# A change to a kernel

A Trainium2 kernel in raw Bass. Each change is traced through the code before it is run; then its result is given, and at the end why.

## The inputs

From the reference program:

~~~python
kernel_name = 'mk_xattn_seq_d4_seqx_r8_778f7b'
~~~

The reference program's inputs, by name, type and shape:

~~~text
x: float32 [4, 256, 256]
ctx_2048: float32 [4, 256, 256]
mask_BxS2_ik0: int32 [4, 256]
mask_Bx1xSxS2_ff0: float32 [4, 1, 256, 256]
L0_xattn_ln1_scale: float32 [256]
L0_xattn_ln1_offset: float32 [256]
L0_xattn_wq1: float32 [256, 2048]
L0_xattn_bq1: float32 [2048]
L0_xattn_wk1: float32 [256, 2048]
L0_xattn_bk1: float32 [2048]
L0_xattn_wv1: float32 [256, 2048]
L0_xattn_bv1: float32 [2048]
L0_xattn_wo1: float32 [2048, 256]
L0_xattn_bo1: float32 [256]
L0_xattn_bias_k1: float32 [1, 1, 16, 128]
L0_xattn_bias_v1: float32 [1, 1, 16, 128]
L0_xattn_ln2_scale: float32 [256]
L0_xattn_ln2_offset: float32 [256]
L0_xattn_wq2: float32 [256, 2048]
L0_xattn_bq2: float32 [2048]
L0_xattn_wk2: float32 [256, 2048]
L0_xattn_bk2: float32 [2048]
L0_xattn_wv2: float32 [256, 2048]
L0_xattn_bv2: float32 [2048]
L0_xattn_wo2: float32 [2048, 256]
L0_xattn_bo2: float32 [256]
L0_xattn_bias_k2: float32 [1, 1, 16, 128]
L0_xattn_bias_v2: float32 [1, 1, 16, 128]
L0_xattn_ln_mlp_scale: float32 [256]
L0_xattn_ln_mlp_offset: float32 [256]
L0_xattn_w_fc1: float32 [256, 1024]
L0_xattn_b_fc1: float32 [1024]
L0_xattn_w_fc2: float32 [1024, 256]
L0_xattn_b_fc2: float32 [256]
L1_xattn_q_w: float32 [256, 256]
L1_xattn_q_b: float32 [256]
L1_xattn_kv_w: float32 [256, 512]
L1_xattn_kv_b: float32 [512]
L1_xattn_out_w: float32 [256, 256]
L1_xattn_out_b: float32 [256]
L1_xattn_postnorm_w: float32 [256]
L1_xattn_mlp_w1: float32 [256, 1024]
L1_xattn_mlp_b1: float32 [1024]
L1_xattn_mlp_w2: float32 [1024, 256]
L1_xattn_mlp_b2: float32 [256]
L2_xattn_Wq: float32 [256, 256]
L2_xattn_bq: float32 [256]
L2_xattn_Wk: float32 [256, 64]
L2_xattn_bk: float32 [64]
L2_xattn_Wv: float32 [256, 64]
L2_xattn_bv: float32 [64]
L2_xattn_Wo: float32 [256, 256]
L2_xattn_bo: float32 [256]
L2_xattn_gamma: float32 [256]
L2_xattn_beta: float32 [256]
L3_xattn_q_w: float32 [256, 256]
L3_xattn_q_b: float32 [256]
L3_xattn_kv_w: float32 [256, 512]
L3_xattn_kv_b: float32 [512]
L3_xattn_out_w: float32 [256, 256]
L3_xattn_out_b: float32 [256]
L3_xattn_postnorm_w: float32 [256]
L3_xattn_mlp_w1: float32 [256, 1024]
L3_xattn_mlp_b1: float32 [1024]
L3_xattn_mlp_w2: float32 [1024, 256]
L3_xattn_mlp_b2: float32 [256]
~~~

## The kernel

This version passes the check below. Parts that the changes do not touch are left out, as marked.

~~~python
from contextlib import ExitStack
import concourse.bass as bass
from concourse import mybir
P = 128
B = 4
S = 256
D = 256
T = B * S
TT = T // P
KT = D // P
QT = S // P
H0, K0 = 16, 128
E0 = H0 * K0
F = 1024
FT = F // P
LN_EPS0 = 1e-5
EPS = 1e-6
# ... lines 18 to 28 left out
class Core:
    def __init__(self, nc, ctx, ins):
# ... lines 31 to 33 left out
        self.cT = self.sb("ctxT", [P, KT, T])
        self.c_hi, self.c_lo = self.sb("c_hi", [P, KT, T], F32R), self.sb("c_lo", [P, KT, T], F32R)
        self.ident = self.sb("ident", [P, P])
        self.cols = self.sb("cols", [P, NCOLS])
        self.stats, self.mv = self.sb("stats", [P, TT, 6]), self.sb("mv", [P, TT, 2])
        self.base, self.power, self.rstd, self.shift = [self.sb(n, [P, TT]) for n in ("base", "power", "rstd", "shift")]
        self.maskrow = nc.dram_tensor("maskrow", (B, 2 * S), F32).ap()
        self.wq, self.wkv = self.sb("wq", [P, KT, D]), self.sb("wkv", [P, KT, 2 * D])
        self.bv_row = self.sb("bv_row", [P, 2 * D])
    def sb(self, name, shape, dt=F32):
        return self.ctx.enter_context(self.nc.sbuf_tensor(name, shape, dt))
    def stage(self, name, holds_others=False):
        return Stage(self, name, holds_others)
# ... lines 47 to 72 left out
        for raw, hi, _ in self.weight_parts():
            self.nc.scalar.activation(hi, raw, ACT.Copy).then_inc(sem, 1)
    def split_low(self, pool, sem):
        for n, (raw, hi, lo) in enumerate(self.weight_parts()):
            pool.wait_ge(sem, n + 1)
            self.nc.gpsimd.tensor_tensor(lo, raw, hi.bitcast(F32), ALU.subtract)
    def clear_used(self, pool):
        for handle in self.used:
            pool.sem_clear(handle)
class Stage:
    def __init__(self, core, name, holds_others):
        self.core, self.name, self.ctx, self.holds_others = core, name, ExitStack(), holds_others
        self.sems = []
# ... lines 86 to 93 left out
    def sb(self, name, shape, dt=F32):
        return self.ctx.enter_context(self.core.nc.sbuf_tensor(f"{self.name}_{name}", shape, dt))
    def psum(self, name, shape):
        return self.ctx.enter_context(self.core.nc.psum_tensor(f"{self.name}_{name}", shape, F32))
    def sem(self, name):
        self.sems.append(self.core.nc.alloc_semaphore(name=f"{self.name}_{name}"))
        return self.sems[-1]
    def slot_sems(self, name, count):
        return [self.sem(f"{name}{n}") for n in range(count)]
# ... lines 103 to 111 left out
def columns(core, name):
    at, count = PLACES[name]
    return core.cols[:, at:at + count]
# ... lines 115 to 128 left out
    core.nc.gpsimd.tensor_tensor(out=half_of(core.rstd, half), in0=half_of(core.base, half),
                                 in1=half_of(core.power, half), op=ALU.pow).then_inc(z.rstd_done, 1)
class LayerNorm:
    SEMS = ("stats_done", "mv_done", "base_done", "rstd_done", "shift_done", "normed_act", "normed_dve", "sc_done",
            "tile_turned", "hi_done", "flat_done", "flat_late", "lo_done")
    def __init__(self, st, core, ahead, scale, offset, factor, z):
        self.core, self.nc, self.ahead, self.z = core, core.nc, ahead, z
        self.scale, self.offset, self.factor = scale, offset, factor
        self.normed, self.flat = st.sb("normed", [P, TT, D]), st.sb("flat", [P, KT, T])
        self.sc = st.sb("sc", [P, 2 * KT])
        self.turned = st.psum("turned", [P, 4, 512])
        self.chunks = [(kt, slice(half * 512, (half + 1) * 512)) for half in range(2) for kt in range(KT)]
# ... lines 141 to 150 left out
        core = self.core
# ... lines 152 to 155 left out
        core = self.core
# ... lines 157 to 162 left out
        for kt in range(KT):
# ... lines 164 to 168 left out
        kt, _ = self.chunks[n]
        return self.nc.scalar.activation(out, self.turned[:, n, :], ACT.Identity, bias=self.sc[:, KT + kt:KT + kt + 1],
                                         scale=self.sc[:, kt:kt + 1])
    def high(self, act, n):
        kt, cols = self.chunks[n]
        act.wait_ge(self.z.sc_done, 2)
        act.wait_ge(self.z.tile_turned, n + 1)
        if n >= KT:
            act.wait_ge(self.z.flat_late, n - KT + 1)
        self.affine(self.ahead.h_hi[:, kt, cols], n).then_inc(self.z.hi_done, 1)
    def flat_early(self, act, n):
        kt, cols = self.chunks[n]
        self.affine(self.flat[:, kt, cols], n).then_inc(self.z.flat_done, 1)
    def flat_after(self, dve, n):
        kt, cols = self.chunks[n]
# ... lines 184 to 188 left out
        kt, cols = self.chunks[n]
# ... lines 190 to 204 left out
        z = type("Semaphores", (), {n: st.sem(n) for n in names})
        norm = LayerNorm(st, core, w, columns(core, "L0_xattn_ln1_scale"), columns(core, "L0_xattn_ln1_offset"),
                         float(K0) ** -0.5, z)
        front = FrontParts(st, core, w)
# ... lines 209 to 342 left out
def layer_norm(core, name, ahead, scale, offset, factor):
    nc = core.nc
    with core.stage(name) as st:
        names = LayerNorm.SEMS + Queries.SEMS + ("w_in0", "w_in1", "rows_in", "hi_split", "raw_hi")
        z = type("Semaphores", (), {n: st.sem(n) for n in names})
        norm = LayerNorm(st, core, ahead, scale, offset, factor, z)
        queries = Queries(core, ahead, norm.turned, z) if ahead.has_queries else None
        with nc.Block() as block:
            @block.sync
            def _(sp):
                ahead.prepare_sync(sp, z)
# ... lines 354 to 370 left out
            def _(pool):
                deviation(core, pool, 1, z, 0)
                core.clear_used(pool)
                if queries:
                    ahead.first_key_bias(pool, z)
                else:
                    ahead.prepare_pool(pool, z)
            @block.vector
            def _(dve):
# ... lines 380 to 397 left out
                if queries:
                    for g in range(2):
                        queries.low(dve, g)
            @block.tensor
            def _(pe):
                for half in range(2):
                    norm.turn(pe, half)
# ... lines 405 to 434 stand in the diff
        msq = st.sb("msq", [P, TT])
        normed = st.sb("normed", [P, TT, D])
        turned = st.psum("turned", [P, 4, 512])
        stats, mv, base, power, rstd = core.stats, core.mv, core.base, core.power, core.rstd
        stats_done, mv_done, msq_done, base_done, rstd_done = [
            st.sem(n) for n in ("stats_done", "mv_done", "msq_done", "base_done", "rstd_done")]
        normed_done, normed_late, tile_turned, hi_done = [
# ... lines 442 to 458 stand in the diff
                                         scale=scale[:, kt:kt + 1]).then_inc(hi_done, 1)
            @block.gpsimd
            def _(pool):
                core.clear_used(pool)
                for half in range(2):
# ... lines 464 to 470 stand in the diff
                    tiles = range(half * HT, (half + 1) * HT)
                    for t in tiles:
                        nc.vector.bn_stats(stats[:, t, :], src[:, t, :]).then_inc(stats_done, 1)
# ... lines 474 to 478 left out
                    nc.vector.tensor_tensor(half_of(msq, half), mean, mean, ALU.mult).then_inc(msq_done, 1)
                    dve.wait_ge(msq_done, half + 1)
                    nc.vector.scalar_tensor_tensor(out=half_of(base, half), in0=half_of(msq, half), scalar=eps,
                                                   in1=var, op0=ALU.add, op1=ALU.add).then_inc(base_done, 1)
                dve.wait_ge(rstd_done, 2)
# ... lines 484 to 489 stand in the diff
                                                   scalar=scale[:, kt:kt + 1], in1=ahead.h_hi[:, kt, cols].bitcast(F32),
# ... lines 491 to 496 stand in the diff
                        for i in range(HT):
                            mm = nc.tensor.transpose(turned[:, KT * half + kt, i * P:(i + 1) * P],
                                                     normed[:, HT * half + i, kt * P:(kt + 1) * P], ident[:])
                        mm.then_inc(tile_turned, 1)
# ... lines 501 to 512 left out
PW = 2 * K0
class Turns:
    PAIR, EVEN = 16, 6
    def __init__(self, follows):
        self.ahead, self.follows = 0, follows
    def groups(self, p, s):
# ... lines 519 to 526 left out
        before = len(self.users(p, 0)) if s else 0
# ... lines 528 to 539 left out
    def v_out(self, p):
# ... lines 541 to 543 left out
class CrossBuffers:
    def __init__(self, st, core):
        self.core, self.i = core, 1
# ... lines 547 to 550 left out
        self.k_hi, self.k_lo = st.sb("k_hi", [P, 2, B, NKP], F32R), st.sb("k_lo", [P, 2, B, NKP], F32R)
        self.v_hi, self.v_lo = [st.sb(n, [P, 2, TT, PW], F32R) for n in ("v_hi", "v_lo")]
        self.one = st.sb("one", [P, 1])
        self.vbias, self.bv_row = st.sb("vbias", [P, E0]), st.sb("bv_row", [P, E0])
        self.next_vbias, self.next_bv = st.sb("next_vbias", [P, PW]), st.sb("next_bv", [P, PW])
        self.bo_row = st.sb("bo_row", [P, D])
        self.q_hi, self.q_lo = st.sb("q_hi", [P, 2, T], F32R), st.sb("q_lo", [P, 2, T], F32R)
# ... lines 558 to 566 left out
        for row, src in ((self.next_vbias, "bias_v"), (self.next_bv, "bv")):
            sp.dma_start(row[:], self.rows_of(src, i)[:, 0:PW].broadcast_to([P, PW])).then_inc(sem, 16)
    def head_columns(self, dve, z):
        bq, bk, bv = (columns(self.core, f"L0_xattn_{v}{self.i}") for v in ("bq", "bk", "bias_v"))
# ... lines 571 to 580 left out
        for part, src in ((self.k_hi, self.bk_hi), (self.k_lo, self.bk_lo)):
# ... lines 582 to 585 left out
    def place(self, name, n, width):
        if isinstance(n, int) and n * width == E0:
            return self.core.ins[f"L0_xattn_{name}{self.i + 1}"][:, 0:width]
        return self.input(name)[:, bass.ds(n * width, width)]
# ... lines 590 to 602 left out
        for row, src in ((self.vbias, "bias_v"), (self.bv_row, "bv"), (self.bo_row, "bo")):
# ... lines 604 to 608 left out
    wo = ins[name % "wo"]
# ... lines 610 to 615 left out
        q_hi, q_lo, k_hi, k_lo, v_hi, v_lo = w.q_hi, w.q_lo, w.k_hi, w.k_lo, w.v_hi, w.v_lo
# ... lines 617 to 630 left out
        z = type("Semaphores", (), {n: st.sem(n) for n in sems})
# ... lines 632 to 708 left out
                def add_bias(tiles):
                    for t in tiles:
                        nc.gpsimd.tensor_tensor(core.x[:, t], core.x[:, t], w.bo_row[:], ALU.add).then_inc(z.bo_added, 1)
# ... lines 712 to 954 left out
    def __init__(self, st, core, w):
        self.core, self.nc, self.w = core, core.nc, w
        self.vb, self.v_sum = st.sb("vb", [P, PW]), st.sb("v_sum", [P, 4, 512])
        self.k_ps, self.v_ps = st.psum("k_ps", [P, 2, 512]), st.psum("v_ps", [P, 2, 512])
        names = ("k_done", "k_hi_done", "vb_set", "v_done", "v_summed", "v_hi_done")
        self.z = type("Semaphores", (), {n: st.sem(n) for n in names})
        self.bias_k = columns(core, "L0_xattn_bk1")[:, 0:1]
# ... lines 962 to 966 left out
    def keys(self, pe, g):
        w, core, cols = self.w, self.core, slice(g * 512, (g + 1) * 512)
        for kt in range(KT):
            mm = self.product(self.k_ps[:, g], (w.wqk_hi[:, 0, 1, kt], w.wqk_lo[:, 0, 1, kt]),
                              (core.c_hi[:, kt, cols], core.c_lo[:, kt, cols]), kt == 0, kt == KT - 1)
        mm.then_inc(self.z.k_done, 1)
# ... lines 973 to 987 left out
        w, core = self.w, self.core
# ... lines 989 to 1009 left out
        hi, lo = [x[:, 0, 2 * j:2 * j + 2].rearrange("p t d -> p (t d)") for x in (self.w.v_hi, self.w.v_lo)]
# ... lines 1011 to 1013 left out
    def __init__(self, core, w, banks, z):
        self.core, self.nc, self.w, self.banks, self.z = core, core.nc, w, banks, z
        self.bias = w.bias_cols[:, 0, 0:1]
    def cols(self, g):
        return slice(g * 512, (g + 1) * 512)
# ... lines 1019 to 1021 left out
        for kt in range(KT):
# ... lines 1023 to 1027 left out
    def high(self, act, g):
        act.wait_ge(self.z.cols_set, 3)
        act.wait_ge(self.z.q_done, g + 1)
        self.nc.scalar.activation(self.w.q_hi[:, 0, self.cols(g)], self.banks[:, g], ACT.Identity, bias=self.bias
                                  ).then_inc(self.z.q_hi_done, 1)
    def low(self, dve, g):
        dve.wait_ge(self.z.cols_set, 3)
        dve.wait_ge(self.z.q_hi_done, g + 1)
        self.nc.vector.scalar_tensor_tensor(out=self.w.q_lo[:, 0, self.cols(g)], in0=self.banks[:, g], scalar=self.bias,
                                            in1=self.w.q_hi[:, 0, self.cols(g)].bitcast(F32), op0=ALU.add,
                                            op1=ALU.subtract)
class MlpBuffers:
    has_queries = False
    def __init__(self, st, core, w1):
        self.core, self.w1 = core, w1
        self.h_hi, self.h_lo = st.sb("h_hi", [P, KT, T], F32R), st.sb("h_lo", [P, KT, T], F32R)
        self.w1_raw = st.sb("w1_raw", [P, 2, KT, F // 2])
        self.w1_hi, self.w1_lo = [st.sb(n, [P, 2, KT, F // 2], F32R) for n in ("w1_hi", "w1_lo")]
    def prepare_sync(self, sp, z):
        for half in range(2):
# ... lines 1048 to 1050 left out
        for half in halves:
# ... lines 1052 to 1054 left out
        for half in range(2):
# ... lines 1056 to 1058 left out
def mlp(core, name, w, b1, w2, b2, gelu, next_layer=None, out=None):
    nc, ins = core.nc, core.ins
    with core.stage(name) as st:
# ... lines 1062 to 1066 left out
        w2_in, b2_in, w2_hi_done, w2_lo_done, h_done, h_out, hi_done, lo_done, y_done, y_out, x_ready, stored = [
            st.sem(n) for n in ("w2_in", "b2_in", "w2_hi_done", "w2_lo_done", "h_done", "h_out", "hi_done", "lo_done",
                                "y_done", "y_out", "x_ready", "stored")]
        next_in, next_hi = st.sem("next_in"), st.sem("next_hi")
        def place(part, n):
            half, f = n // FT, n % FT
            return part[:, f, half * 512:(half + 1) * 512]
        with nc.Block() as block:
# ... lines 1075 to 1125 left out
            def _(act):
                for n in range(2 * FT):
# ... lines 1128 to 1132 left out
                    if 2 <= n < 6:
                        part = slice((n - 2) * FT // 4, (n - 1) * FT // 4)
# ... lines 1135 to 1139 left out
            def _(dve):
# ... lines 1141 to 1144 left out
                for n in range(2 * FT):
                    dve.wait_ge(h_out, n + 1)
                    nc.vector.tensor_copy(place(hid_hi, n), hid[:, n % 4]).then_inc(hi_done, 1)
# ... lines 1148 to 1151 left out
                    if 3 <= n < 3 + TT:
                        nc.vector.tensor_tensor(core.x[:, n - 3], core.x[:, n - 3], b2_row[:], ALU.add
                                                ).then_inc(x_ready, 1)
                trailing(2 * FT - 1)
                for t in range(TT):
# ... lines 1157 to 1169 stand in the diff
        self.layer, self.grouped = layer, layer == 2
        self.HD = 8 if self.grouped else 16
        self.NQ = 8 if self.grouped else 4
        self.quads = B * self.NQ
        self.NK = S if self.grouped else 2 * S
        self.NKT = self.NK // P
        self.W = 4 * self.HD
        self.scale = self.HD ** -0.5 if self.grouped else 1.0 / self.HD
        self.HALF, self.MASK_ROW, self.MAX_ROW = P // 2, 3 * self.HD, 3 * self.HD + 1
        self.UNIT, self.STACKED = 24 * 16, 12 * 16
class HeadParts:
    def __init__(self, st, name):
        self.q = [st.sb(f"{name}_q_{part}", [P, T], F32R) for part in ("hi", "lo")]
        self.k = [st.sb(f"{name}_k_{part}", [P, B, 2, S], F32R) for part in ("hi", "lo")]
    def load_head(self, c, eng, g, j, q_st, k_st, sem, kinds="kq"):
        a, half = divmod(j, 2)
# ... lines 1186 to 1195 left out
class SecondUnit:
    def __init__(self, core, c):
        self.q = core.nc.dram_tensor(f"q_second{c.layer}", (2, P // 2, T), F32).ap()
        self.k = core.nc.dram_tensor(f"k_second{c.layer}", (2, P // 2, B * c.NK), F32).ap()
    def store(self, eng, parts, sem):
        for part in range(2):
            eng.dma_start(self.k[part], parts.k[part][P // 2:P].bitcast(F32).rearrange("c b s t -> c (b s t)")
                          ).then_inc(sem, 16)
            eng.dma_start(self.q[part], parts.q[part][P // 2:P].bitcast(F32)).then_inc(sem, 16)
    def load(self, c, eng, is_k, dst, sem):
        stack = (self.k if is_k else self.q).rearrange("u (a s d) n -> u s d a n", s=2, d=c.HD)
        for half in range(2):
            for n in range(3):
                rows = slice(half * c.HALF + n * c.HD, half * c.HALF + (n + 1) * c.HD)
                part = ((0, 0, 1) if is_k else (1, 0, 0))[n]
                eng.dma_start(dst[rows].bitcast(F32).rearrange("d a b n -> d a (b n)"), stack[part, half]
                              ).then_inc(sem, 16)
def pair_projections(core, c, late, second_unit, q_st, k_st, v_st):
    nc, L = core.nc, c.layer
    with core.stage(f"p{L}") as st:
# ... lines 1216 to 1219 left out
        turned, qk_ps = st.psum("turned", [P, 4, 512]), st.psum("qk_ps", [P, 4, 512])
        names = ("tile_turned", "x_hi_done", "x_lo_done", "qk_done", "qk_hi", "qk_lo", "v_done", "v_out",
                 "ones_set", "rows_in", "first_in", "stored")
        z = type("Semaphores", (), {n: st.sem(n) for n in names})
        bq, bk = columns(core, f"L{L}_xattn_q_b"), columns(core, f"L{L}_xattn_kv_b")
        v_bias = core.bv_row[:].rearrange("p (o h d two) -> p o h d two", o=1, d=c.HD, two=2)[:, :, :, :, 1]
        chunks = [(kt, slice(half * 512, (half + 1) * 512)) for half in range(2) for kt in range(KT)]
        order = [(True, 0), (True, 1), (False, 0)]
        groups = [(is_k, m, src, half) for m in range(KT) for is_k, src in order for half in range(2)]
        first_k, first_q = 4, 6
        tiles = [(src, b) for src in range(2) for b in range(B)]
        def place(part, g):
            is_k, m, src, half = groups[g]
            if is_k:
                return blocks[m].k[part][:, 2 * half:2 * half + 2, src, :]
            return blocks[m].q[part][:, half * 512:(half + 1) * 512].rearrange("p (b t) -> p b t", t=S)
# ... lines 1236 to 1238 left out
        with nc.Block() as block:
            @block.gpsimd
            def _(pool):
                core.clear_used(pool)
                nc.gpsimd.memset(ones[:], 1.0).then_inc(z.ones_set, 1)
                nc.gpsimd.memset(v_st[:, :, :, :, c.HD:c.HD + 1], 1.0)
# ... lines 1245 to 1300 left out
            def _(act):
# ... lines 1302 to 1305 left out
                def high(g):
                    act.wait_ge(z.qk_done, g + 1)
                    nc.scalar.activation(place(0, g), qk_ps[:, g % 4].rearrange("p (b t) -> p b t", t=S),
                                         ACT.Identity, bias=bias(g)).then_inc(z.qk_hi, 1)
# ... lines 1310 to 1317 left out
            def _(dve):
# ... lines 1319 to 1322 left out
                for g in range(len(groups)):
                    dve.wait_ge(z.qk_hi, g + 1)
                    nc.vector.scalar_tensor_tensor(out=place(1, g),
                                                   in0=qk_ps[:, g % 4].rearrange("p (b t) -> p b t", t=S),
                                                   scalar=bias(g), in1=place(0, g).bitcast(F32),
                                                   op0=ALU.add, op1=ALU.subtract).then_inc(z.qk_lo, 1)
                for n, (src, b) in enumerate(tiles):
                    dve.wait_ge(z.v_done, n + 1)
                    nc.vector.tensor_tensor(v_st[:, b, QT * src:QT * src + QT, :, 0:c.HD],
                                            turned[:, n % 4].rearrange("p (j h d) -> p j h d", j=QT, d=c.HD),
                                            v_bias.broadcast_to([P, QT, D // c.HD, c.HD]), ALU.add
                                            ).then_inc(z.v_out, 1)
def load_keys(c, sp, k_stack, k_st, b, sem):
    for j in range(4):
        sp.dma_start(k_st[32 * j:32 * j + 3 * c.HD, b].bitcast(F32),
                     k_stack[:, :, :, b * S:(b + 1) * S].rearrange("g n d t -> (n d) g t")).then_inc(sem, 16)
def load_queries(c, sp, q_stack, q_st, b, gs, sem):
# ... lines 1340 to 1453 stand in the diff
    act_steps = steps("E0 E1 O0 E2 E3")
    dve_steps = steps("S0 S1 X0")
    def rounds(body):
# ... lines 1457 to 1459 left out
    with core.stage(f"s{L}") as st:
# ... lines 1461 to 1471 left out
                 "x_out")
        z = type("Semaphores", (), {n: st.sem(n) for n in names})
        batch_in = st.slot_sems("batch_in", B)
# ... lines 1475 to 1484 stand in the diff
                for i in range(c.quads):
                    for h in range(NH):
                        u = NH * i + h
# ... lines 1488 to 1509 left out
            def _(dve):
                def maxima(i, pair):
                    dve.wait_ge(z.s_done, 2 * i + pair + 1)
                    for h in range(2 * pair, 2 * pair + 2):
                        wait(dve, z.below_done, QT * (NH * (i - 2) + h + 1))
                        for qt in range(QT):
                            nc.vector.tensor_tensor_reduce(
                                out=masked[:, i % 2, h, qt], in0=s_ps[:, h, qt], in1=mask[:, i // NQ * QT + qt],
                                scale=1.0, scalar=-3.0e38, op0=ALU.add, op1=ALU.max,
# ... lines 1519 to 1587 left out
def pair_attention(core, c, late, second_unit, o_all, q_st, k_st, v_st):
    nc, L = core.nc, c.layer
    HD, NKT, HALF, NQ = c.HD, c.NKT, c.HALF, c.NQ
# ... lines 1591 to 1601 left out
    with core.stage(f"s{L}") as st:
# ... lines 1603 to 1611 left out
        z = type("Semaphores", (), {n: st.sem(n) for n in names})
# ... lines 1613 to 1615 left out
        slots = [(q_st[:, 0], k_st[:, 0]), (q_st[:, 1], k_st[:, 1]), (q_third, k_third)]
        with nc.Block() as block:
            @block.gpsimd
            def _(pool):
                core.clear_used(pool)
# ... lines 1621 to 1700 left out
            def _(pe):
# ... lines 1702 to 1728 left out
                def values(kt, i):
# ... lines 1730 to 1764 left out
def project_out(core, name, c, o_all, wo, bo, dst, next_layer=None):
    nc, ins = core.nc, core.ins
    with core.stage(name) as st:
        w_sb, b_row, oT = st.sb("w", [P, KT, D]), st.sb("b_row", [P, D]), st.sb("oT", [P, KT, T])
        t_ps, y_ps = st.psum("t_ps", [P, 4, 512]), st.psum("y_ps", [P, 4, 512])
        w_in, b_in, turned, t_out, x_ready, y_done, y_out = [
            st.sem(n) for n in ("w_in", "b_in", "turned", "t_out", "x_ready", "y_done", "y_out")]
        next_in, next_hi = st.sem("next_in"), st.sem("next_hi")
        per = P // c.W
        with nc.Block() as block:
# ... lines 1775 to 1792 stand in the diff
                    for kt in range(KT):
                        for n in range(4):
                            b, qt = 2 * half + n // QT, n % QT
                            mm = nc.tensor.transpose(t_ps[:, KT * half + kt, n * P:(n + 1) * P],
                                                     o_all[:, qt, b * c.NQ + kt * per:b * c.NQ + (kt + 1) * per]
                                                     .rearrange("p g w -> p (g w)"), core.ident[:])
                        mm.then_inc(turned, 1)
# ... lines 1800 to 1822 left out
def final_norm(core, name, gamma, beta):
    nc, ins = core.nc, core.ins
    with core.stage(name) as st:
# ... lines 1826 to 1831 left out
        with nc.Block() as block:
            @block.sync
            def _(sp):
                for row, src in ((g_row, gamma), (b_row, beta)):
                    sp.dma_start(row[:], ins[src].rearrange("(o n) -> o n", o=1).broadcast_to([P, D])
                                 ).then_inc(rows_in, 16)
            @block.gpsimd
            def _(pool):
                core.clear_used(pool)
                nc.gpsimd.memset(power[:], -0.5).then_inc(power_set, 1)
                pool.wait_ge(power_set, 1)
                pool.wait_ge(base_done, 1)
                nc.gpsimd.tensor_tensor(out=rstd[:], in0=base[:], in1=power[:], op=ALU.pow).then_inc(rstd_done, 1)
            @block.vector
            def _(dve):
# ... lines 1847 to 1851 left out
                dve.wait_ge(mv_done, TT)
                nc.vector.tensor_scalar(base[:], mv[:, :, 1], EPS, None, ALU.add).then_inc(base_done, 1)
                dve.wait_ge(rstd_done, 1)
                dve.wait_ge(rows_in, 32)
                for t in range(TT):
                    nc.vector.tensor_scalar(core.x[:, t], core.x[:, t], mv[:, t, 0:1], rstd[:, t:t + 1], ALU.subtract,
                                            ALU.mult).then_inc(x_norm, 1)
                for t in range(TT):
                    dve.wait_ge(x_norm, t + 1)
                    nc.vector.tensor_tensor(core.x[:, t], core.x[:, t], g_row[:], ALU.mult).then_inc(x_scaled, 1)
# ... lines 1862 to 1873 stand in the diff
        with core.stage(f"l{layer}", holds_others=True) as st:
            if c.grouped:
# ... lines 1876 to 1886 stand in the diff
                late = HeadParts(st, "late")
# ... lines 1888 to 1901 stand in the diff
        with core.stage("x", holds_others=True) as st:
            ahead = CrossBuffers(st, core)
            opening(core, ahead)
            cross_attention0(core, 1, ahead)
            ahead.i = 2
            layer_norm(core, "n02", ahead, columns(core, "L0_xattn_ln2_scale"), columns(core, "L0_xattn_ln2_offset"),
                       float(K0) ** -0.5)
            cross_attention0(core, 2, ahead)
        with core.stage("parts", holds_others=True) as st:
            core.hold_parts(st)
# ... lines 1912 to 1920 stand in the diff
    from concourse.bass_utils import run_bass_kernel_spmd
    nc = bacc.Bacc("TRN2", target_bir_lowering=False, num_devices=1)
    arrays, ins = {}, {}
    cols = np.zeros((P, NCOLS), np.float32)
# ... lines 1925 to 1932 left out
    for name, value in laid_out.items():
        a = np.ascontiguousarray(value)
        arrays[name] = a
        ins[name] = nc.dram_tensor(name, a.shape, mybir.dt.from_np(a.dtype), kind="ExternalInput").ap()
# ... lines 1937 to 1940 left out
~~~

## The check

Each version is built for the chip and then run in the instruction-level simulator with its race detector on. The run must end, and the outputs must be finite and agree with the reference within bounds. A version can fail by a data race, a semaphore race, a deadlock, NaN or inf, wrong values, a read of memory that it has not written, or a refusal by the build. The simulator fills memory that was never written with NaN and refuses most reads of bytes that still belong to an earlier tile.

## Change 1, to the kernel above

~~~diff
--- before.py
+++ after.py
@@ -405,30 +405,62 @@
                 if queries:
                     for g in range(2):
                         queries.products(pe, g)
-def turn(core, name, src, xT):
-    nc, ident = core.nc, core.ident
-    with core.stage(name) as st:
-        turned = st.psum("turned", [P, 4, 512])
-        tile_turned = st.sem("tile_turned")
-        chunks = [(kt, slice(half * 512, (half + 1) * 512)) for half in range(2) for kt in range(KT)]
-        with nc.Block() as block:
-            @block.gpsimd
-            def _(pool):
-                core.clear_used(pool)
-            @block.vector
-            def _(dve):
-                for n, (kt, cols) in enumerate(chunks):
-                    dve.wait_ge(tile_turned, n + 1)
-                    nc.vector.tensor_copy(xT[:, kt, cols], turned[:, n, :])
-            @block.tensor
-            def _(pe):
-                for half in range(2):
-                    for kt in range(KT):
-                        for i in range(4):
-                            mm = nc.tensor.transpose(turned[:, KT * half + kt, i * P:(i + 1) * P],
-                                                     src[:, 4 * half + i, kt * P:(kt + 1) * P], ident[:])
-                        mm.then_inc(tile_turned, 1)
-def rms_turn(core, name, src, ahead, eps, scale):
+class WideFront:
+    KW = 64
+    def __init__(self, st, core):
+        self.core, self.nc, self.c = core, core.nc, Small(2)
+        self.q_stack = core.nc.dram_tensor("q_stack2", (self.c.NQ, 4, 3, self.c.HD, T), F32).ap()
+        self.k_stack = core.nc.dram_tensor("k_stack2", (self.c.NQ, 3, self.c.HD, T), F32).ap()
+        self.v_tok = st.sb("v_tok", [P, TT, self.KW])
+        self.k_stored, self.q_late = st.sem("k_stored"), st.sem("q_late")
+class WideKeys:
+    def __init__(self, st, front):
+        self.front, self.core, self.nc = front, front.core, front.nc
+        KW = front.KW
+        self.f = st.sb("k_f", [KW, T])
+        self.hi, self.lo = st.sb("k_hi", [KW, T], F32R), st.sb("k_lo", [KW, T], F32R)
+        self.k_ps, self.v_ps = st.psum("k_ps", [P, 2, 512]), st.psum("v_ps", [P, TT, KW])
+        self.k_done, self.v_done, self.f_done, self.hi_done, self.lo_done = [
+            st.sem(n) for n in ("k_done", "v_done", "k_f_done", "k_hi_done", "k_lo_done")]
+        self.bias = columns(self.core, "L2_xattn_bk")[0:KW, 0:1]
+    def cols(self, half):
+        return slice(half * 512, (half + 1) * 512)
+    def keys(self, pe, half):
+        KW, core = self.front.KW, self.core
+        for kt in range(KT):
+            mm = self.nc.tensor.matmul(self.k_ps[0:KW, half], core.wkv[:, kt, 0:KW], core.cT[:, kt, self.cols(half)],
+                                       start=(kt == 0), stop=(kt == KT - 1))
+        mm.then_inc(self.k_done, 1)
+    def values(self, pe):
+        KW, core = self.front.KW, self.core
+        for t in range(TT):
+            for kt in range(KT):
+                mm = self.nc.tensor.matmul(self.v_ps[:, t], core.cT[:, kt, t * P:(t + 1) * P],
+                                           core.wkv[:, kt, KW:2 * KW], start=(kt == 0), stop=(kt == KT - 1))
+        mm.then_inc(self.v_done, 1)
+    def high(self, act, half):
+        cols = self.cols(half)
+        act.wait_ge(self.k_done, half + 1)
+        self.nc.scalar.activation(self.f[:, cols], self.k_ps[0:self.front.KW, half], ACT.Identity, bias=self.bias
+                                  ).then_inc(self.f_done, 1)
+        act.wait_ge(self.f_done, half + 1)
+        self.nc.scalar.activation(self.hi[:, cols], self.f[:, cols], ACT.Copy).then_inc(self.hi_done, 1)
+    def low(self, pool, half):
+        cols = self.cols(half)
+        pool.wait_ge(self.hi_done, half + 1)
+        self.nc.gpsimd.tensor_tensor(self.lo[:, cols], self.f[:, cols], self.hi[:, cols].bitcast(F32), ALU.subtract
+                                     ).then_inc(self.lo_done, 1)
+    def store(self, sp):
+        for part, (kept, slots) in enumerate(((self.hi, (0, 2)), (self.lo, (1,)))):
+            sp.wait_ge((self.hi_done, self.lo_done)[part], 2)
+            for n in slots:
+                sp.dma_start(self.front.k_stack[:, n], kept[:].bitcast(F32)).then_inc(self.front.k_stored, 16)
+    def add_bias(self, dve):
+        KW = self.front.KW
+        row = self.core.bv_row[:, 0:KW].rearrange("p (o w) -> p o w", o=1)
+        dve.wait_ge(self.v_done, 1)
+        self.nc.vector.tensor_tensor(self.front.v_tok[:], self.v_ps[:], row.broadcast_to([P, TT, KW]), ALU.add)
+def rms_turn(core, name, src, ahead, eps, scale, front=None):
     nc, ident = core.nc, core.ident
     HT = TT // 2
     with core.stage(name) as st:
@@ -442,17 +474,24 @@
             st.sem(n) for n in ("normed_done", "normed_late", "tile_turned", "hi_done")]
         z = type("Semaphores", (), {n: st.sem(n) for n in ("w_in0", "w_in1", "hi_split")})
         chunks = [(kt, slice(half * 512, (half + 1) * 512)) for half in range(2) for kt in range(KT)]
+        keys = WideKeys(st, front) if front else None
         with nc.Block() as block:
             @block.sync
             def _(sp):
                 ahead.prepare_sync(sp, z)
+                if keys:
+                    keys.store(sp)
             @block.scalar
             def _(act):
+                if keys:
+                    keys.high(act, 0)
                 ahead.prepare_scalar(act, z)
                 act.wait_ge(rstd_done, 1)
                 for t in range(HT):
                     nc.scalar.activation(normed[:, t], src[:, t], ACT.Copy, scale=rstd[:, t:t + 1]
                                          ).then_inc(normed_done, 1)
+                if keys:
+                    keys.high(act, 1)
                 for n, (kt, cols) in enumerate(chunks):
                     act.wait_ge(tile_turned, n + 1)
                     nc.scalar.activation(ahead.h_hi[:, kt, cols], turned[:, n, :], ACT.Identity, bias=0.0,
@@ -464,7 +503,11 @@
                     pool.wait_ge(base_done, half + 1)
                     nc.gpsimd.tensor_tensor(out=half_of(rstd, half), in0=half_of(base, half), in1=half_of(power, half),
                                             op=ALU.pow).then_inc(rstd_done, 1)
+                if keys:
+                    keys.low(pool, 0)
                 ahead.prepare_pool(pool, z)
+                if keys:
+                    keys.low(pool, 1)
             @block.vector
             def _(dve):
                 for half in range(2):
@@ -484,6 +527,8 @@
                 for t in range(HT, TT):
                     nc.vector.tensor_scalar(normed[:, t, :], src[:, t, :], rstd[:, t:t + 1], None, ALU.mult
                                             ).then_inc(normed_late, 1)
+                if keys:
+                    keys.add_bias(dve)
                 for n, (kt, cols) in enumerate(chunks):
                     dve.wait_ge(hi_done, n + 1)
                     nc.vector.scalar_tensor_tensor(out=ahead.h_lo[:, kt, cols], in0=turned[:, n, :],
@@ -491,6 +536,10 @@
                                                    op0=ALU.mult, op1=ALU.subtract)
             @block.tensor
             def _(pe):
+                if keys:
+                    for half in range(2):
+                        keys.keys(pe, half)
+                    keys.values(pe)
                 for half in range(2):
                     pe.wait_ge((normed_done, normed_late)[half], HT)
                     for kt in range(KT):
@@ -1157,13 +1206,13 @@
                     dve.wait_ge(y_done, t + 1)
                     dve.wait_ge(x_ready, t + 1)
                     nc.vector.tensor_tensor(core.x[:, t], y_ps[:, t % 4, 0:D], core.x[:, t], ALU.add).then_inc(y_out, 1)
-def norm_and_mlp(core, layer, src, w1, b1, w2, b2, gelu, next_layer=None, out=None, scale=None, offset=None):
+def norm_and_mlp(core, layer, src, w1, b1, w2, b2, gelu, next_layer=None, out=None, scale=None, offset=None, front=None):
     with core.stage(f"w{layer}", holds_others=True) as st:
         w = MlpBuffers(st, core, w1)
         if layer == 0:
             layer_norm(core, f"r{layer}", w, scale, offset, 1.0)
         else:
-            rms_turn(core, f"r{layer}", src, w, EPS, scale)
+            rms_turn(core, f"r{layer}", src, w, EPS, scale, front)
         mlp(core, f"m{layer}", w, b1, w2, b2, gelu, next_layer, out)
 class Small:
     def __init__(self, layer):
@@ -1340,114 +1389,93 @@
     for j in range(4):
         sp.dma_start(q_st[32 * j:32 * j + 3 * c.HD, b, gs].bitcast(F32),
                      q_stack[gs, j, :, :, b * S:(b + 1) * S].rearrange("g n d t -> (n d) g t")).then_inc(sem, 16)
-def wide_projections(core, c, xT, q_stack, k_stack, q_st, k_st, v_st, mask):
+def wide_projections(core, c, front, q_st, k_st, v_st, mask):
     nc, ins, L = core.nc, core.ins, c.layer
     with core.stage(f"p{L}") as st:
-        KW = 64
-        wq, wkv, bv_row = core.wq, core.wkv, core.bv_row
-        KP = KW
-        q_f, q_hi, q_lo = (st.sb("q_f", [P, KT, T]), st.sb("q_hi", [P, KT, T], F32R), st.sb("q_lo", [P, KT, T], F32R))
-        k_f = st.sb("k_f", [KP, T])
-        k_hi, k_lo = st.sb("k_hi", [KP, T], F32R), st.sb("k_lo", [KP, T], F32R)
-        qk_ps, v_ps = st.psum("qk_ps", [P, 4, 512]), st.psum("v_ps", [P, 4, 512])
-        mask_in, qk_done, qk_f, qk_hi, qk_lo, v_done, v_out = [
-            st.sem(n) for n in ("mask_in", "qk_done", "qk_f", "qk_hi", "qk_lo", "v_done", "v_out")]
-        v_zero, v_ones, first_in = [st.sem(n) for n in ("v_zero", "v_ones", "first_in")]
-        k_stored, q_stored = st.sem("k_stored"), st.slot_sems("q_stored", KT)
-        bq, bk = columns(core, f"L{L}_xattn_bq"), columns(core, f"L{L}_xattn_bk")
-        k_cols = lambda kt: wkv[:, kt, 0:KW]
-        v_cols = lambda kt: wkv[:, kt, KW:2 * KW]
-        v_bias = bv_row[:, 0:KW]
-        groups = [(True, 0, half) for half in range(2)] + [(False, m, half) for m in range(KT) for half in range(2)]
-        def places(part_q, part_k, g):
-            is_k, m, half = groups[g]
-            cols = slice(half * 512, (half + 1) * 512)
-            return part_k[:, cols] if is_k else part_q[:, m, cols]
-        def store(sp, part, is_k, m):
-            if is_k:
-                for n in ((0, 2), (1,))[part]:
-                    sp.dma_start(k_stack[:, n], (k_hi, k_lo)[part][:].bitcast(F32)).then_inc(k_stored, 16)
-                return
-            heads = q_stack.rearrange("g j n d t -> (g j) n d t")[P // c.HD * m:P // c.HD * (m + 1)]
-            for n in ((0, 1), (2,))[part]:
-                sp.dma_start(heads[:, n], (q_hi, q_lo)[part][:, m].bitcast(F32)).then_inc(q_stored[m], 16)
+        xT, q_f = st.sb("xT", [P, KT, T]), st.sb("q_f", [P, KT, T])
+        q_hi, q_lo = st.sb("q_hi", [P, KT, T], F32R), st.sb("q_lo", [P, KT, T], F32R)
+        turned, q_ps = st.psum("turned", [P, 4, 512]), st.psum("q_ps", [P, 4, 512])
+        names = ("mask_in", "tile_turned", "x_act", "x_dve", "q_done", "q_f", "q_hi", "q_lo", "v_zero", "first_in",
+                 "q_stored0", "q_stored1")
+        z = type("Semaphores", (), {n: st.sem(n) for n in names})
+        bq = columns(core, f"L{L}_xattn_bq")
+        heads = front.q_stack.rearrange("g j n d t -> (g j) n d t")
+        groups = [(m, half) for half in range(2) for m in range(KT)]
+        def cols(half):
+            return slice(half * 512, (half + 1) * 512)
+        def place(part, g):
+            m, half = groups[g]
+            return part[:, m, cols(half)]
         with nc.Block() as block:
             @block.gpsimd
             def _(pool):
                 core.clear_used(pool)
-                nc.gpsimd.memset(v_st[:], 0.0).then_inc(v_zero, 1)
-                pool.wait_ge(v_zero, 1)
-                nc.gpsimd.memset(v_st[:, :, :, c.HD:c.HD + 1], 1.0).then_inc(v_ones, 1)
+                nc.gpsimd.memset(v_st[:], 0.0).then_inc(z.v_zero, 1)
+                pool.wait_ge(z.v_zero, 1)
+                nc.gpsimd.memset(v_st[:, :, :, c.HD:c.HD + 1], 1.0)
+                for t in range(TT):
+                    b, kt = t // QT, t % QT
+                    nc.gpsimd.tensor_copy(v_st[:, b * c.NQ:(b + 1) * c.NQ, kt, 0:c.HD],
+                                          front.v_tok[:, t].rearrange("p (g w) -> p g w", w=c.HD))
             @block.sync
             def _(sp):
+                def store(g, sem):
+                    m, half = groups[g]
+                    out = heads[P // c.HD * m:P // c.HD * (m + 1), :, :, cols(half)]
+                    sp.wait_ge(z.q_hi, g + 1)
+                    for n in range(2):
+                        sp.dma_start(out[:, n], place(q_hi, g).bitcast(F32)).then_inc(sem, 16)
+                    sp.wait_ge(z.q_lo, g + 1)
+                    sp.dma_start(out[:, 2], place(q_lo, g).bitcast(F32)).then_inc(sem, 16)
+                sp.wait_ge(front.k_stored, 3 * 16)
+                load_keys(c, sp, front.k_stack, k_st, 0, z.first_in)
                 sp.dma_start(mask[:], ins["mask_Bx1xSxS2_ff0"].rearrange("b o (t p) k -> p (b o t) k", p=P)
-                             ).then_inc(mask_in, 16)
-                def stores(g):
-                    is_k, m, _ = groups[g]
-                    for part in range(2):
-                        sp.wait_ge((qk_hi, qk_lo)[part], g + 1)
-                        store(sp, part, is_k, m)
-                stores(1)
-                stores(3)
-                sp.wait_ge(k_stored, 16 * 3)
-                load_keys(c, sp, k_stack, k_st, 0, first_in)
-                stores(5)
-                sp.wait_ge(q_stored[0], 16 * 3)
-                load_queries(c, sp, q_stack, q_st, 0, slice(0, c.NQ // 2), first_in)
-                sp.wait_ge(mask_in, 16)
-                sp.wait_ge(q_stored[1], 16 * 3)
-                sp.wait_ge(first_in, 16 * 8)
+                             ).then_inc(z.mask_in, 16)
+                store(0, z.q_stored0)
+                store(1, z.q_stored1)
+                sp.wait_ge(z.q_stored0, 3 * 16)
+                load_queries(c, sp, front.q_stack, q_st, 0, slice(0, c.NQ // 2), z.first_in)
+                for g in range(2, 4):
+                    store(g, front.q_late)
+                sp.wait_ge(z.mask_in, 16)
+                sp.wait_ge(z.q_stored1, 3 * 16)
+                sp.wait_ge(z.first_in, 16 * 8)
             @block.tensor
             def _(pe):
-                for g, (is_k, m, half) in enumerate(groups):
-                    if g >= 4:
-                        pe.wait_ge(qk_f, g - 3)
-                    rhs = core.cT if is_k else xT
+                for half in range(2):
                     for kt in range(KT):
-                        lhs = k_cols(kt) if is_k else wq[:, kt, m * P:(m + 1) * P]
-                        mm = nc.tensor.matmul(qk_ps[0:KP if is_k else P, g % 4], lhs,
-                                              rhs[:, kt, half * 512:(half + 1) * 512],
+                        for i in range(4):
+                            mm = nc.tensor.transpose(turned[:, KT * half + kt, i * P:(i + 1) * P],
+                                                     core.x[:, 4 * half + i, kt * P:(kt + 1) * P], core.ident[:])
+                        mm.then_inc(z.tile_turned, 1)
+                for g, (m, half) in enumerate(groups):
+                    pe.wait_ge(z.x_act, half + 1)
+                    pe.wait_ge(z.x_dve, half + 1)
+                    for kt in range(KT):
+                        mm = nc.tensor.matmul(q_ps[:, g], core.wq[:, kt, m * P:(m + 1) * P], xT[:, kt, cols(half)],
                                               start=(kt == 0), stop=(kt == KT - 1))
-                    mm.then_inc(qk_done, 1)
-                for t in range(TT):
-                    if t >= 4:
-                        pe.wait_ge(v_out, t - 3)
-                    for kt in range(KT):
-                        mm = nc.tensor.matmul(v_ps[:, t % 4, 0:KW], core.cT[:, kt, t * P:(t + 1) * P], v_cols(kt),
-                                              start=(kt == 0), stop=(kt == KT - 1))
-                    mm.then_inc(v_done, 1)
+                    mm.then_inc(z.q_done, 1)
             @block.vector
             def _(dve):
-                for g, (is_k, m, half) in enumerate(groups):
-                    dve.wait_ge(qk_done, g + 1)
-                    ps, out = qk_ps[0:KP if is_k else P, g % 4], places(q_f, k_f, g)
-                    if is_k:
-                        nc.vector.tensor_scalar(out, ps, bk[0:KP, m:m + 1], None, ALU.add).then_inc(qk_f, 1)
-                    else:
-                        nc.vector.tensor_scalar(out, ps, bq[:, m:m + 1], c.scale, ALU.add, ALU.mult
-                                                ).then_inc(qk_f, 1)
-                    if g:
-                        dve.wait_ge(qk_hi, g)
-                        nc.vector.tensor_tensor(places(q_lo, k_lo, g - 1), places(q_f, k_f, g - 1),
-                                                places(q_hi, k_hi, g - 1).bitcast(F32), ALU.subtract
-                                                ).then_inc(qk_lo, 1)
-                dve.wait_ge(qk_hi, len(groups))
-                g = len(groups) - 1
-                nc.vector.tensor_tensor(places(q_lo, k_lo, g), places(q_f, k_f, g),
-                                        places(q_hi, k_hi, g).bitcast(F32), ALU.subtract).then_inc(qk_lo, 1)
-                dve.wait_ge(v_ones, 1)
-                for t in range(TT):
-                    dve.wait_ge(v_done, t + 1)
-                    b, kt = t // QT, t % QT
-                    nc.vector.tensor_tensor(v_st[:, b * c.NQ:(b + 1) * c.NQ, kt, 0:c.HD],
-                                            v_ps[:, t % 4, 0:KW].rearrange("p (g w) -> p g w", w=c.HD),
-                                            v_bias.rearrange("p (g w) -> p g w", w=c.HD), ALU.add).then_inc(v_out, 1)
+                for half in range(2):
+                    dve.wait_ge(z.tile_turned, KT * half + 1)
+                    nc.vector.tensor_copy(xT[:, 0, cols(half)], turned[:, KT * half]).then_inc(z.x_dve, 1)
+                for g, (m, _) in enumerate(groups):
+                    dve.wait_ge(z.q_done, g + 1)
+                    nc.vector.tensor_scalar(place(q_f, g), q_ps[:, g], bq[:, m:m + 1], c.scale, ALU.add, ALU.mult
+                                            ).then_inc(z.q_f, 1)
+                    dve.wait_ge(z.q_hi, g + 1)
+                    nc.vector.tensor_tensor(place(q_lo, g), place(q_f, g), place(q_hi, g).bitcast(F32), ALU.subtract
+                                            ).then_inc(z.q_lo, 1)
             @block.scalar
             def _(act):
+                for half in range(2):
+                    act.wait_ge(z.tile_turned, KT * half + 2)
+                    nc.scalar.activation(xT[:, 1, cols(half)], turned[:, KT * half + 1], ACT.Copy).then_inc(z.x_act, 1)
                 for g in range(len(groups)):
-                    act.wait_ge(qk_f, g + 1)
-                    nc.scalar.activation(places(q_hi, k_hi, g), places(q_f, k_f, g), ACT.Copy).then_inc(qk_hi, 1)
-def wide_attention(core, c, q_stack, k_stack, o_all, q_st, k_st, v_st, mask):
+                    act.wait_ge(z.q_f, g + 1)
+                    nc.scalar.activation(place(q_hi, g), place(q_f, g), ACT.Copy).then_inc(z.q_hi, 1)
+def wide_attention(core, c, front, o_all, q_st, k_st, v_st, mask):
     nc, L = core.nc, c.layer
     HD, NQ, NKT, NH = c.HD, c.NQ, c.NKT, 4
     pe_steps = steps("S0 S1 T0 T1 P0 P1 T2 T3 X0")
@@ -1475,10 +1503,12 @@
         with nc.Block() as block:
             @block.sync
             def _(sp):
-                load_queries(c, sp, q_stack, q_st, 0, slice(NQ // 2, NQ), batch_in[0])
+                load_queries(c, sp, front.q_stack, q_st, 0, slice(NQ // 2, NQ), batch_in[0])
                 for b in range(1, B):
-                    load_keys(c, sp, k_stack, k_st, b, batch_in[b])
-                    load_queries(c, sp, q_stack, q_st, b, slice(0, NQ), batch_in[b])
+                    load_keys(c, sp, front.k_stack, k_st, b, batch_in[b])
+                    if b == B // 2:
+                        sp.wait_ge(front.q_late, 6 * 16)
+                    load_queries(c, sp, front.q_stack, q_st, b, slice(0, NQ), batch_in[b])
             @block.gpsimd
             def _(pool):
                 core.clear_used(pool)
@@ -1775,18 +1805,18 @@
             @block.gpsimd
             def _(pool):
                 core.clear_used(pool)
-                if next_layer:
+                if next_layer == 3:
                     core.split_low(pool, next_hi)
             @block.scalar
             def _(act):
-                if next_layer:
+                if next_layer == 3:
                     core.split_high(act, next_in, next_hi)
             @block.sync
             def _(sp):
                 sp.dma_start(w_sb[:], ins[wo].rearrange("(t p) n -> p t n", p=P)).then_inc(w_in, 16)
                 sp.dma_start(b_row[:], ins[bo].rearrange("(o n) -> o n", o=1).broadcast_to([P, D])).then_inc(b_in, 16)
                 if next_layer:
-                    core.load_projections(sp, next_layer, next_in)
+                    sp.wait_ge(next_in, core.load_projections(sp, next_layer, next_in))
             @block.tensor
             def _(pe):
                 for half in range(2):
@@ -1862,12 +1892,9 @@
                 for t in range(TT):
                     dve.wait_ge(x_scaled, t + 1)
                     nc.vector.tensor_tensor(core.x[:, t], core.x[:, t], b_row[:], ALU.add)
-def small_layer(core, layer, wo, bo, out=None):
+def small_layer(core, layer, wo, bo, front, out=None):
     nc = core.nc
     c = Small(layer)
-    if c.grouped:
-        q_stack = nc.dram_tensor(f"q_stack{layer}", (c.NQ, 4, 3, c.HD, T), F32).ap()
-        k_stack = nc.dram_tensor(f"k_stack{layer}", (c.NQ, 3, c.HD, T), F32).ap()
     with core.stage(f"a{layer}", holds_others=True) as outer:
         o_all = outer.sb("o_all", [P, QT, c.quads, c.W])
         a_tok = core.x if c.grouped else o_all[:].rearrange("p q (g r) w -> p (q g) (r w)", r=D // c.W)
@@ -1876,11 +1903,8 @@
                 q_st, k_st = (st.sb(n, [P, B, c.NQ, S], F32R) for n in ("q_st", "k_st"))
                 v_st = st.sb("v_st", [P, c.quads, c.NKT, 32])
                 mask = st.sb("mask", [P, B * QT, S])
-                with core.stage(f"x{layer}", holds_others=True) as turned:
-                    xT = turned.sb("xT", [P, KT, T])
-                    turn(core, f"t{layer}", core.x, xT)
-                    wide_projections(core, c, xT, q_stack, k_stack, q_st, k_st, v_st, mask)
-                wide_attention(core, c, q_stack, k_stack, o_all, q_st, k_st, v_st, mask)
+                wide_projections(core, c, front, q_st, k_st, v_st, mask)
+                wide_attention(core, c, front, o_all, q_st, k_st, v_st, mask)
             else:
                 q_st, k_st = st.sb("q_st", [P, 2, 2, B, S], F32R), st.sb("k_st", [P, 2, 2, B, c.NK], F32R)
                 v_st = st.sb("v_st", [P, B, c.NKT, 4 * c.NQ, c.HD + 1])
@@ -1888,14 +1912,14 @@
                 second_unit = SecondUnit(core, c)
                 pair_projections(core, c, late, second_unit, q_st, k_st, v_st)
                 pair_attention(core, c, late, second_unit, o_all, q_st, k_st, v_st)
-            project_out(core, f"o{layer}", c, o_all, wo, bo, a_tok, 3 if layer == 2 else None)
+            project_out(core, f"o{layer}", c, o_all, wo, bo, a_tok, {1: 2, 2: 3}.get(layer))
         if c.grouped:
             final_norm(core, f"n{layer}", "L2_xattn_gamma", "L2_xattn_beta")
         else:
             name = f"L{layer}_xattn_%s"
             norm_and_mlp(core, layer, a_tok, name % "mlp_w1", name % "mlp_b1", name % "mlp_w2", name % "mlp_b2",
-                         ACT.Gelu_apprx_tanh, 2 if layer == 1 else None, out,
-                         scale=columns(core, name % "postnorm_w"))
+                         ACT.Gelu_apprx_tanh, None, out, scale=columns(core, name % "postnorm_w"),
+                         front=front if layer == 1 else None)
 def program(nc, ins, out):
     with ExitStack() as ctx:
         core = Core(nc, ctx, ins)
@@ -1912,9 +1936,10 @@
             norm_and_mlp(core, 0, core.x, "L0_xattn_w_fc1", "L0_xattn_b_fc1", "L0_xattn_w_fc2", "L0_xattn_b_fc2",
                          ACT.Gelu, 1, scale=columns(core, "L0_xattn_ln_mlp_scale"),
                          offset=columns(core, "L0_xattn_ln_mlp_offset"))
-            small_layer(core, 1, "L1_xattn_out_w", "L1_xattn_out_b")
-            small_layer(core, 2, "L2_xattn_Wo", "L2_xattn_bo")
-            small_layer(core, 3, "L3_xattn_out_w", "L3_xattn_out_b", out)
+            front = WideFront(st, core)
+            small_layer(core, 1, "L1_xattn_out_w", "L1_xattn_out_b", front)
+            small_layer(core, 2, "L2_xattn_Wo", "L2_xattn_bo", front)
+            small_layer(core, 3, "L3_xattn_out_w", "L3_xattn_out_b", front, out)
 def kernel(**inputs):
     import numpy as np
     import concourse.bacc as bacc
~~~

### Trace

1. The diff, hunk by hunk.
 - `turn` is removed. `WideFront` adds `v_tok`, `q_stack2`, `k_stack2` and semaphores `k_stored`, `q_late`. `WideKeys` adds `k_f`, `k_hi`, `k_lo`, PSUM `k_ps` and `v_ps`, and five semaphores.
 - `rms_turn` gains `front` and inserts key work on all five engines.
 - `norm_and_mlp` passes `front` on.
 - `wide_projections` now does the x transposes and q; k stores leave it, and the last q stores move to `q_late`.
 - `wide_attention` loads from `front` stacks and waits `q_late` at batch 2.
 - `project_out` splits only for layer 3 and waits on `next_in`.
 - `small_layer` moves the layer 2 weight load from the layer 1 MLP to its output projection, and `program` creates `front` and passes it on.

2. Are layer 2 weights in `core.wkv` before `keys.keys` reads them? `project_out` for layer 1 now has `next_layer` 2 and runs `sp.wait_ge(next_in, core.load_projections(sp, next_layer, next_in))`, in a stage before `r1`. The return value of `load_projections` is in left-out lines. `pair_projections`, the last printed layer 1 user of `bv_row`, is an earlier stage. Layer 3 weights are loaded in `project_out` of layer 2, after `wide_projections` used `core.wq`. This order holds.

3. PSUM in `r1`: `turned` takes 4 banks, `k_ps` 2, and `v_ps` is 8 * 64 * 4 = 2048 bytes, one bank; 7 of 8. Do eight groups in one bank break accumulation? In `values`, t=0 runs kt=0 with start and kt=1 with stop before t=1 starts. The Trainium skill's PSUM page says a first matmul clears bits over the whole bank, but not data, so finished groups keep their sums; only two groups open at once would be hurt. `add_bias` waits `v_done` once, on the last matmul. It has one PSUM input, which is legal.

4. Deadlock in `r1`? PE runs keys 0, keys 1, values, with no waits, so `k_done` reaches 2 and `v_done` 1. ACT `high(0)` needs `k_done` 1 and passes. `high(1)` comes after four `normed` activations that need `rstd_done` 1, which Pool gives from `base_done` 1. Pool `low(0)` needs `hi_done` 1; `low(1)` needs 2 and follows `prepare_pool`. The SP queue reaches `store` after `prepare_sync`, then waits `hi_done` 2 and `lo_done` 2. DVE `add_bias` needs `v_done` 1. No cycle appears; the bodies of the `prepare_*` calls are partly left out.

5. Who waits for the k stores? `store` issues three transfers: `hi` to slots 0 and 2, `lo` to slot 1, each `then_inc(self.front.k_stored, 16)`. Final value 48. Within `r1` nothing waits on `k_stored`. The first wait is in `wide_projections`: `sp.wait_ge(front.k_stored, 3 * 16)`. For `k_stack2` in DRAM that closes the write-to-read order.

6. What about the source bytes? `self.hi, self.lo` come from `st.sb("k_hi", ...)`, where `st` is the `r1` stage, which ends with `rms_turn`. Next, `mlp` opens stage `m1` inside the same `w1` stage. After `normed` (8 KiB per partition), `k_f`, `k_hi` and `k_lo` take 4 KiB each, so the stores read roughly offsets 12 to 20 KiB of the space `r1` used. `mlp` allocates its own w2 and hidden buffers from that freed space. `place` indexes FT=8 columns of 1024 floats, so `hid_hi` alone is 32 KiB. It is written by DVE with `nc.vector.tensor_copy(place(hid_hi, n), ...)`. Overlap with the 8 KiB of `k_hi`/`k_lo` is very likely; the exact allocation order is left out.

7. Does anything order those writes after the stores' reads? The stores are the last items on the `r1` SP queue. For these SP stores, `Block` ends and stage exit synchronise instruction streams at best; the Trainium skill's DMA page says the ordering available is the completion semaphore, and issue is not completion. `k_stored` is awaited only in `p2`, after all of `m1`. The removed code treated this differently: it had `sp.wait_ge(k_stored, 16 * 3)` and both `q_stored` waits inside the stage owning the source. Stage exit (lines 86 to 93) is left out. A drain of foreign DMA counts there is not shown, and `k_stored` belongs to the `parts` stage, so the `r1` stage's list does not hold it. This is an unordered read against writes.

8. Same question for `q_late`. In `wide_projections`, groups 2 and 3 (half 1, m 0 and 1) issue six stores from `q_hi` and `q_lo` with `front.q_late`, target 96. The block's closing waits are `mask_in`, `q_stored1` and `first_in`; none covers `q_late`. Being issued earlier on the SP queue gives no completion. `p2` then releases `xT`, `q_f`, `q_hi`, `q_lo` at 8 KiB each. Stage `s2` allocates `masked`, indexed [P, 2, 4, QT, S]: 16 KiB if fp32, plus further tensors, over the same region. `sp.wait_ge(front.q_late, 6 * 16)` stands before batch 2's query loads on SP, and DVE writes in batch 0 do not wait on it. It closes only DRAM, where columns from 512 on are first needed by batch 2. A second unordered reuse is likely.

9. DRAM of q: `store(0)` and `store(1)` cover half 0, both m. Waits of 48 on `q_stored0` and `q_stored1` precede their loads. Batch 0 heads 0 to 3 need m=0 only: 16 flat heads of 4 per group give groups 0 to 3. That agrees.

10. `wide_projections` compute: `turned` 4 banks plus `q_ps` 4 makes 8. DVE copies bank KT*half after count KT*half+1, ACT bank KT*half+1 after count KT*half+2; PE waits both per half. `q_f` to `q_hi` to `q_lo` runs 1 to 4 with a wait each. On Pool, the ones column 8 and the copies to columns 0 to 7 are disjoint, and both follow `v_zero`. `v_tok` was finished two stages earlier.

11. Semaphores: `k_stored` and `q_late` are each awaited only at their totals, 48 and 96. No ambiguous wait follows.

12. Weighing. Arithmetic, deadlock and DRAM order hold. The first fault met is the `k_hi`/`k_lo` stores still unordered when `m1` reuses their SBUF, with the `q_late` stores repeating it in `s2`. Unseen stage-exit lines could close both, but on the printed lines a data race is the forecast.

Verdict before the run: it fails with a data race (chance of passing: 33 in 100).

### Result

The version failed with a data race.

~~~text
RaceCondition: Single-core race (core 0)
WRITE(s2_below) without proper synchronization with prior op READ(p2_q_hi) that updates parts_q_late to 32, but this WRITE only waited on parts_q_late >= 0 since its last clear or decrement (6 increments before that are not counted). The prior op is SDMA packets on HWDGE queue of SP (qSPDynamicHW) engines 0,1,2,3,4,5,6,7,8,9,10,11,12,13,14,15 (#271 on engine 0).
Prior Instruction I-10987 :  SP DMACopy out=[dt.float32@q_stack2_set+8704:[[24576, 16], [1024, 8], [1, 512]]] in=[dt.float32@p2_q_hi_set+512:[[2048, 128], [1, 1], [1, 512]]] queue=qSPDynamicHW mode=Copy oob_is_err=True cce_op=AluOpType.bypass single_packet=False ant_dge_precooked=False  update:S[parts_q_late]+=16
Current Instruction I-11132 :  PL TensorScalarPtr out=[dt.float32@s2_below_set+256:[[4096, 128], [1, 256]]] in=[dt.float32@s2_masked_set+256:[[4096, 128], [1, 256]], -1, dt.float32@s2_mx_set+1:[[16, 128], [1, 1]]] op0=AluOpType.mult reverse0=False op1=AluOpType.add reverse1=False apply_transpose=False is_tensor_scalar_addr=False is_scalar_tensor_tensor=False is_tensor_tensor_scan=False negate_second_output=False  update:S[s2_below_done]++1
~~~

## Trying a fix

Step 8 found it: `p2_q_hi` is read by the store taking `parts_q_late` to 32, while Pool's write of `s2_below` waited for 0. The `p2` block must await all 96. Steps 6 and 7 name the same slip for `k_stored`, likely real, so `store` gets its wait of 48.

~~~diff
--- before.py
+++ after.py
@@ -456,4 +456,5 @@
             for n in slots:
                 sp.dma_start(self.front.k_stack[:, n], kept[:].bitcast(F32)).then_inc(self.front.k_stored, 16)
+        sp.wait_ge(self.front.k_stored, 3 * 16)
     def add_bias(self, dve):
         KW = self.front.KW
@@ -1440,4 +1441,5 @@
                 sp.wait_ge(z.mask_in, 16)
                 sp.wait_ge(z.q_stored1, 3 * 16)
+                sp.wait_ge(front.q_late, 6 * 16)
                 sp.wait_ge(z.first_in, 16 * 8)
             @block.tensor
@@ -1507,6 +1509,4 @@
                 for b in range(1, B):
                     load_keys(c, sp, front.k_stack, k_st, b, batch_in[b])
-                    if b == B // 2:
-                        sp.wait_ge(front.q_late, 6 * 16)
                     load_queries(c, sp, front.q_stack, q_st, b, slice(0, NQ), batch_in[b])
             @block.gpsimd
~~~

Both source stages now end only after their stores have landed: three k stores give 48, and two groups of three q stores give 96. The later `q_late` wait moves forward on the same SP stream, so batch 2 stays ordered. No store depends on work after the waits, and no space is added. A hidden fault in `s2` or a left-out stage exit remains the risk, and it looks small. Chance of passing: 88 in 100.

The patched version passed the check.

The pass confirms that the wait for 96 at the end of `p2` cures the race on `p2_q_hi`; the patched version was not run on a chip. It orders more than needed: all of `s2` follows the late stores, so that overlap is lost. "must await all 96" is false: half 1 of `q_hi` and `q_lo` could be held in the stage around both calls if the space allows, which the printed lines do not show, or the writes in `s2` that reuse those bytes could wait for the count. The `k_stored` wait, tested by no run alone, guesses at left-out lines.

## Why change 1 failed

By the Trainium skill's DMA page, the full completion count shows that a transfer has ended, and issue on a queue does not. A write by Pool over the source therefore needs that count first, or some other order after the store's reads. Before the change, `q_stored[0]` and `q_stored[1]` were both awaited at 48 inside the stage that owned the source. The change put the stores of half 1 on `q_late`, which only the SP stream awaited, in `s2`, so nothing held Pool's write of `s2_below` until those stores had read `q_hi`. A chip could thus store overwritten q; not run.

The trace in hindsight. Right kind, but the trace ranked another pair first. Step 8 decided it: "A second unordered reuse is likely" is the reported fault. The step named `masked` and the DVE writes; the reported write is Pool's, to `s2_below`, one of its "further tensors".

Step 12 is false: "The first fault met is the `k_hi`/`k_lo` stores". `m1` runs before `s2`, and no race on the k stores was reported there. The passing run of the patched version cannot settle that pair, since it came with an added `k_stored` wait.

Steps 6 and 7 rested on unseen allocation and stage-exit lines, so step 7's flat "This is an unordered read against writes" was not shown. Step 7 also left out that, within one queue of one DMA engine, a later packet's write comes after an earlier packet's read. Later awaited SP loads in `m1` may cover the k reads; those lines are not printed.

To carry over. When a DMA store's completion wait moves to a later stage, check that its SBUF source outlives that wait, or that the writes which reuse the source are ordered after the store's reads in another way; a wait that guards the DRAM reader does not by itself protect the source from writes in the next stage that are not ordered after that wait.
